# A change to a kernel

A Trainium2 kernel in raw Bass. Each change is traced through the code before it is run; then its result is given, and at the end why.

## The inputs

From the reference program:

~~~python
kernel_name = 'mk_dlrm_tower_d1_rec_r8_d1d704'
~~~

The reference program's inputs, by name, type and shape:

~~~text
dense_ctx: float32 [1024, 16]
ids: int32 [1024, 39]
tbl_0: float32 [1250, 16]
tbl_1: float32 [12500, 16]
tbl_2: float32 [1250, 16]
tbl_3: float32 [12500, 16]
tbl_4: float32 [12500, 16]
tbl_5: float32 [12500, 16]
tbl_6: float32 [125000, 16]
tbl_7: float32 [1000, 16]
tbl_8: float32 [1250, 16]
tbl_9: float32 [12500, 16]
tbl_10: float32 [1000, 16]
tbl_11: float32 [1000, 16]
tbl_12: float32 [125000, 16]
tbl_13: float32 [1250, 16]
tbl_14: float32 [12500, 16]
tbl_15: float32 [125000, 16]
tbl_16: float32 [12500, 16]
tbl_17: float32 [1250, 16]
tbl_18: float32 [12500, 16]
tbl_19: float32 [1000, 16]
tbl_20: float32 [12500, 16]
tbl_21: float32 [1250, 16]
tbl_22: float32 [125000, 16]
tbl_23: float32 [1000, 16]
tbl_24: float32 [1250, 16]
tbl_25: float32 [125000, 16]
tbl_26: float32 [1250, 16]
tbl_27: float32 [12500, 16]
tbl_28: float32 [12500, 16]
tbl_29: float32 [125000, 16]
tbl_30: float32 [12500, 16]
tbl_31: float32 [12500, 16]
tbl_32: float32 [12500, 16]
tbl_33: float32 [1000, 16]
tbl_34: float32 [1250, 16]
tbl_35: float32 [1000, 16]
tbl_36: float32 [1250, 16]
tbl_37: float32 [1250, 16]
tbl_38: float32 [12500, 16]
W_top1: float32 [272, 512]
b_top1: float32 [512]
W_top2: float32 [512, 256]
b_top2: float32 [256]
W_top3: float32 [256, 1]
L0_rec_W1: float32 [128, 39, 39]
L0_rec_b1: float32 [128]
L0_rec_W2: float32 [128, 128, 39]
L0_rec_b2: float32 [128]
~~~

## The kernel

This version passes the check below. Parts that the changes do not touch are left out, as marked.

~~~python
import itertools
from contextlib import ExitStack
import numpy as np
import concourse.bass as bass
from concourse import mybir
from concourse.alu_op_type import AluOpType as ALU
ACT = mybir.ActivationFunctionType
F32 = mybir.dt.float32
F32R = mybir.dt.float32r
I32 = mybir.dt.int32
P = 128
B, M, D = 1024, 39, 16
S = 128
CTX = 16
F1, F2 = 512, 256
BT = 32
Q = P // BT
DT = D // Q
N = DT * P
TILES = B // BT
PAIRS = 2 * TILES
LOOKUPS = -(-M // Q)
LOOKED = 8
SOON = 4
SHIFTS = (M + 1) // 2
ZP = 15
K1 = P
C1 = -(-(SHIFTS * M - ZP) // K1)
SPLIT = (0, 1, 2, 3, 4, 5)
ZH, ZW, ZL = 2 * M, 96, 112
ONE_H, ONE_L = ZH + ZP, ZW + ZP
MB = 4
MA = 12
MD = M - MA
D_BANKS = -(-MD // MB)
A_BANKS = -(-MA // MB)
D_LAST = 5
ORDER = "DDADDADDAD"
EARLY = 1
LATE = 4
SLOTS = len(ORDER)
TILE_SLOTS = 2 * SLOTS
RING = 3
assert ORDER.count("D") == D_BANKS and ORDER.count("A") == A_BANKS
BK_ACC1, BK_T = 6, 7
STT_PER_PAIR = 2 * MD + 2
ACT_PER_PAIR = 2 * MA
ADDS_PER_PAIR = A_BANKS + 3
LAST_ADDS = 4
LOOKUPS_FIRST, LOOKUPS_NEXT = 3 * LOOKUPS, 5
FIRST_TILES = 2
GROUPS = ((0, 512), (512, 960), (960, 1024))
def fields(kind, j):
    if kind == "D":
        return range(MB * j, min(MB * j + MB, MD))
    if kind == "L":
        return range(MB * (D_LAST + j), min(MB * (D_LAST + j) + MB, MD))
    return range(MD + MB * j, min(MD + MB * j + MB, M))
def d_banks(p):
    return D_LAST if p == PAIRS - 1 else D_BANKS
# ... lines 61 to 76 left out
BANK_SLOTS = bank_order()
BANKS = [bank for banks in BANK_SLOTS for bank in banks]
NTH = {bank: n for n, bank in enumerate(BANKS)}
LAST_BANKS = [2 * (n % RING) + sub for n in range(len(BANKS) - 3, len(BANKS)) for sub in range(2)]
TAIL_1, TAIL_2, TAIL_3 = (BK_ACC1, *LAST_BANKS[0:3]), LAST_BANKS[3:5], LAST_BANKS[5]
def stt_count(p, j):
    return p * STT_PER_PAIR + 2 * sum(len(fields("D", k)) for k in range(j + 1)) + 2 * (j == d_banks(p) - 1)
def act_count(p, j):
    return p * ACT_PER_PAIR + 2 * sum(len(fields("A", k)) for k in range(j + 1))
def last_count(j):
    return PAIRS * ACT_PER_PAIR + 2 * sum(len(fields("L", k)) for k in range(j + 1))
def layer1_steps(p, s):
    slot = SLOTS * p + s
    if 2 * slot <= C1:
        return [(1, v) for v in (2 * slot, 2 * slot + 1) if v <= C1]
    for t in range(2, TILES):
        at = TILE_SLOTS * (t - 2)
        first, apart = (15, 1) if t == 2 else (at + 11, 2) if t < SOON else (at + 6, 3)
        v, rest = divmod(slot - first, apart)
        if rest == 0 and 0 <= v <= C1:
            return [(t, v)]
    return []
def is_split(t, v):
    return t >= SOON and v in SPLIT
def splits(t, v):
    return sum(is_split(u, w) for u in range(t + 1) for w in range(C1) if (u, w) <= (t, v))
def split_after(p, j):
    slots = [s for s, kind in enumerate(ORDER) if kind == "D"] + [SLOTS]
    return [at for s in range(slots[j], slots[j + 1]) for at in layer1_steps(p, s) if is_split(*at)]
PUT_DVE, PUT_ACT = (0, 1), (2, 3)
def split_pair(t):
    return 2 * t - 4 if t < SOON else 2 * t - 5
SPLIT_IN = {split_pair(t): t for t in range(2, TILES)}
def turn_step(p, s):
    t = SPLIT_IN.get(p - 1)
    return t if t is not None and s == (3 if t == 2 else 0 if t < SOON else 4) else None
def lookups(p):
    return 7 if p < 6 else 6
def high_slots(p):
    return (6, 7) if p == 0 else (0, 1) if SPLIT_IN[p] < SOON else (3, 6)
def sums_step(p, s):
    return p // 2 - 1 if p % 2 == 0 and p and s == 5 else None
MLP_AT = {}
for g, tile, at in ((0, 17, (0, 8, 11, 14, 20, 28, 34)), (1, 30, (8, 11, 14, 17, 20, 23, 27))):
    for s, step in zip(at, [(1, c) for c in range(F1 // P)] + [(2, c) for c in range(F2 // P)] + [(3, 0)]):
        MLP_AT[TILE_SLOTS * tile + s] = (g, *step)
def mlp_step(p, s):
    return MLP_AT.get(SLOTS * p + s)
# ... lines 125 to 137 left out
STAGED = staging_uses()
STAGING = list(STAGED)
MLP_STEPS = [use[1:] for use in STAGING if use[0] == "mlp"]
def cin_tower(nc, table, ids_first, ids, first_row, w1a, w1b, fold, w2, b2, sel, ident, rows_sum, wt1, wt1c, bt1, wt2, bt2, wt3, ctx_t, out):
    with ExitStack() as stack:
        def sb(name, shape, dt=F32):
            return stack.enter_context(nc.sbuf_tensor(name, shape, dt))
        def sem(name):
            return stack.enter_context(nc.semaphore(name))
        ps = stack.enter_context(nc.psum_tensor("ps", [P, 8, N], F32))
        ids_sb = sb("ids_sb", [P, TILES, LOOKUPS], I32)
        first_row_sb = sb("first_row_sb", [P, LOOKUPS], I32)
        rows = sb("rows", [P, TILES, LOOKUPS], I32)
        looked = sb("looked", [P, LOOKED, LOOKUPS, D])
        e = sb("e", [P, TILES, M, DT])
        prod = sb("prod", [P, LOOKED, ZP * DT])
        e_hl = sb("e_hl", [P, LOOKED, P, DT])
        x0t = sb("x0t", [P, 2, N], F32R)
        sel_st = sb("sel_st", [2 * M, C1, K1])
        sel_r = sb("sel_r", [2 * M, C1, K1], F32R)
        ident_sb = sb("ident_sb", [P, P])
        rows_sum_sb = sb("rows_sum_sb", [P, BT])
        w1_sb = sb("w1_sb", [K1, C1 + 1, S])
# ... lines 161 to 181 left out
        xu = sb("xu", [S, 2 * BT])
        p1 = sb("p1", [S, B])
        p2t = sb("p2t", [S, B])
        bt1_sb = sb("bt1_sb", [P, F1 // P])
        bt2_sb = sb("bt2_sb", [P, F2 // P])
        wt1_sb = sb("wt1_sb", [P, 2, F1])
        wt1c_sb = sb("wt1c_sb", [CTX, F1])
        wt2_sb = sb("wt2_sb", [P, F1 // P, F2])
        wt3_sb = sb("wt3_sb", [P, F2 // P])
        ctx_sb = sb("ctx_sb", [CTX, B])
        hid1 = w2_st[:, 0:F1 // P * N].rearrange("p (c n) -> p c n", n=N)
        hid2 = w2_st[:, F1 // P * N:(F1 + F2) // P * N].rearrange("p (c n) -> p c n", n=N)
        y_sb = w2_st[0:1, (F1 + F2) // P * N:(F1 + F2) // P * N + B]
        s_ids = sem("s_ids")
        s_ids_all = sem("s_ids_all")
        s_sel = sem("s_sel")
        s_w1 = sem("s_w1")
        s_w2a = sem("s_w2a")
        s_w2d = sem("s_w2d")
        s_const = sem("s_const")
        s_mlpw = sem("s_mlpw")
        s_rows = sem("s_rows")
        s_look = [sem(f"s_look{t}") for t in range(TILES)]
        s_put = [sem(f"s_put{t}") for t in range(FIRST_TILES, TILES)]
        s_put_act = sem("s_put_act")
        s_put_dve = sem("s_put_dve")
        s_eh = sem("s_eh")
        s_el = sem("s_el")
        s_el_first = sem("s_el_first")
# ... lines 211 to 216 left out
        s_full = sem("s_full")
# ... lines 218 to 237 left out
        s_fsum = sem("s_fsum")
# ... lines 239 to 245 left out
        mlp_weights = ((wt1_sb[:], wt1), (wt1c_sb[:], wt1c), (wt2_sb[:], wt2), (wt3_sb[:], wt3), (bt1_sb[:], bt1),
                       (bt2_sb[:], bt2), (ctx_sb[:], ctx_t))
        def emb(p, sub, m):
            return e[:, p // 2, m, 2 * (p % 2) + sub:2 * (p % 2) + sub + 1]
        def put_in_place(t, k, q):
            return (e[q * BT:(q + 1) * BT, t, k:M:Q, :],
                    looked[k * BT:(k + 1) * BT, t % LOOKED, 0:len(range(k, M, Q)), q * DT:(q + 1) * DT])
        def wait_put(engine, t):
            if t < FIRST_TILES:
                engine.wait_ge(s_put_act, Q * len(PUT_ACT) * (t + 1))
                engine.wait_ge(s_put_dve, Q * len(PUT_DVE) * (t + 1))
            else:
                engine.wait_ge(s_put[t - FIRST_TILES], 16 * Q * Q)
        def multiplied_out(engine, t):
            wait_put(engine, t)
            if t >= LOOKED:
                engine.wait_ge(s_eh, 3 * (t - LOOKED + 1))
            x = [e[:, t, m:m + ZP, :].rearrange("p m d -> p (m d)") for m in (0, SHIFTS - 1)]
            engine.tensor_tensor(prod[:, t % LOOKED, :], *x, ALU.mult).then_inc(s_prod_first if t < FIRST_TILES else s_prod, 1)
        def low_parts(engine, t):
            done, hl = s_el_first if t < FIRST_TILES else s_el, e_hl[:, t % LOOKED, :, :].rearrange("p m d -> p (m d)")
            engine.wait_ge(s_eh, 3 * t + 1)
            engine.tensor_tensor(hl[:, M * DT:2 * M * DT], e[:, t, :, :].rearrange("p m d -> p (m d)"), hl[:, 0:M * DT],
                                 ALU.subtract).then_inc(done, 1)
            engine.wait_ge(s_eh, 3 * t + 2)
            engine.tensor_tensor(hl[:, ZL * DT:(ZL + ZP) * DT], prod[:, t % LOOKED, :], hl[:, ZH * DT:(ZH + ZP) * DT],
                                 ALU.subtract).then_inc(done, 1)
        def y_bank(n, sub, width):
            return ps[:, 2 * (n % RING) + sub, 0:width]
        def drained(n):
            kind, p, j = BANKS[n]
            if kind == "L":
                return s_fy, last_count(j)
            return (s_stt, stt_count(p, j)) if kind == "D" else (s_fy, act_count(p, j))
        P1_OPS = 4
        with nc.Block() as block:
            @block.sync
            def _(sp):
                sp.dma_start(ids_sb[:, 0:FIRST_TILES, :], ids_first).then_inc(s_ids, 16)
                sp.dma_start(first_row_sb[:], first_row).then_inc(s_ids, 16)
                for dst, src in ((w1_sb[:], w1a), (w1b_sb[:], w1b), (fold_sb[:], fold)):
                    sp.dma_start(dst, src).then_inc(s_w1, 16)
                sp.dma_start(sel_st[:], sel).then_inc(s_sel, 16)
                sp.dma_start(ids_sb[:, FIRST_TILES:TILES, :], ids).then_inc(s_ids_all, 16)
                for dst, src in constants:
                    sp.dma_start(dst, src).then_inc(s_const, 16)
                sp.dma_start(w2_st[:, MD * S:], w2[:, MD * S:]).then_inc(s_w2a, 16)
                sp.dma_start(w2_st[:, 0:MD * S], w2[:, 0:MD * S]).then_inc(s_w2d, 16)
                sp.wait_ge(s_look[0], 16 * LOOKUPS)
                for dst, src in mlp_weights:
                    sp.dma_start(dst, src).then_inc(s_mlpw, 16)
                for t in range(FIRST_TILES, TILES):
                    sp.wait_ge(s_look[t], 16 * LOOKUPS)
                    for k in range(Q):
                        for q in range(Q):
                            sp.dma_start(*put_in_place(t, k, q)).then_inc(s_put[t - FIRST_TILES], 16)
                sp.wait_ge(s_tail, 7)
                sp.dma_start(out, y_sb).then_inc(s_out, 16)
                sp.wait_ge(s_out, 16)
            @block.gpsimd
            def _(pool):
                def look_up(n):
                    t, j = divmod(n, LOOKUPS)
                    if j == 0 and t >= LOOKED:
                        wait_put(pool, t - LOOKED)
                    nc.gpsimd.indirect_dma_start(
                        looked[:, t % LOOKED, j, :], None, table, bass.IndirectOffsetOnAxis(rows[:, t, j:j + 1], 0)
                    ).then_inc(s_look[t], 16)
                def added(p, k, j, out, a, b):
                    pool.wait_ge(s_fy, act_count(p, j))
                    if k:
                        pool.wait_ge(s_fsum, ADDS_PER_PAIR * p + k)
                    nc.gpsimd.tensor_tensor(out, a, b, ALU.add).then_inc(s_fsum, 1)
                def first_fields(p):
                    f = fy[:, p % 2, :, 0, :]
                    added(p, 0, 0, f, f, b2_sb[:].rearrange("p (o s) -> p o s", o=1).to_broadcast([P, 2, S]))
                def middle_fields(p):
                    added(p, 1, 1, fy[:, p % 2, :, 0:4, :], fy[:, p % 2, :, 0:4, :], fy[:, p % 2, :, 4:8, :])
                def four_to_two(p, k, j, m):
                    added(p, k, j, fy[:, p % 2, :, m:m + 2, :], fy[:, p % 2, :, m:m + 2, :], fy[:, p % 2, :, m + 2:m + 4, :])
                def last_two(p):
                    added(p, 4, 2, fy[:, p % 2, :, 0:2, :], fy[:, p % 2, :, 0:2, :], fy[:, p % 2, :, 8:10, :])
                def whole_sum(p):
                    if p >= LATE + 2:
                        pool.wait_ge(s_stt, stt_count(p - 2, 0))
                    elif p >= 2:
                        pool.wait_ge(s_late, 2 * (p - 1))
                    added(p, 5, 2, fsum[:, p % 2, :, :], fy[:, p % 2, :, 0, :], fy[:, p % 2, :, 1, :])
                def last_sum():
                    p, h, n = PAIRS - 1, (PAIRS - 2) % 2, ADDS_PER_PAIR * PAIRS
                    pool.wait_ge(s_fy, last_count(0))
                    pool.wait_ge(s_fsum, n)
                    nc.gpsimd.tensor_tensor(fy[:, h, :, 0:2, :], fy[:, h, :, 0:2, :], fy[:, h, :, 2:4, :], ALU.add).then_inc(s_fsum, 1)
                    pool.wait_ge(s_fy, last_count(1))
                    pool.wait_ge(s_fsum, n + 1)
                    nc.gpsimd.tensor_tensor(fy[:, h, :, 0:2, :], fy[:, h, :, 0:2, :], fy[:, h, :, 4:6, :], ALU.add).then_inc(s_fsum, 1)
                    pool.wait_ge(s_fsum, n + 2)
                    nc.gpsimd.tensor_tensor(fy[:, h, :, 0, :], fy[:, h, :, 0, :], fy[:, h, :, 6, :], ALU.add).then_inc(s_fsum, 1)
                    pool.wait_ge(s_stt, stt_count(p - 1, 0))
                    pool.wait_ge(s_fsum, n + 3)
                    nc.gpsimd.tensor_tensor(fsum[:, h, :, :], fy[:, h, :, 0, :], fy[:, h, :, 1, :], ALU.add).then_inc(s_fsum, 1)
                def position_sum(t):
                    pool.wait_ge(s_x1, t + 1)
                    src, n = x1[:, t % 2, :], P1_OPS * t
                    for half, dst in ((2 * P, xs[:]), (P, xt[:]), (2 * BT, xu[:]), (BT, p1[:, t * BT:(t + 1) * BT])):
                        if n:
                            pool.wait_ge(s_p1, n)
                        nc.gpsimd.tensor_tensor(dst, src[:, 0:half], src[:, half:2 * half], ALU.add).then_inc(s_p1, 1)
                        src, n = dst, n + 1
                pool.wait_ge(s_rows, 1)
                for n in range(FIRST_TILES * LOOKUPS):
                    look_up(n)
                pool.wait_ge(s_rows, 2)
                for n in range(FIRST_TILES * LOOKUPS, LOOKUPS_FIRST):
                    look_up(n)
                pool.wait_ge(s_const, 16 * len(constants))
                first_fields(0)
                middle_fields(0)
# ... lines 364 to 372 left out
                for p in range(PAIRS):
# ... lines 374 to 377 left out
                    def look_ahead(count):
                        for k in itertools.islice(ahead, count):
                            look_up(k)
                    if mine_soon:
                        multiplied_out(nc.gpsimd, mine)
                    look_ahead(1)
                    if mine is not None and not mine_soon:
                        multiplied_out(nc.gpsimd, mine)
                    if then < PAIRS:
                        middle_fields(then)
                    look_ahead(1)
                    if mine_soon:
                        low_parts(nc.gpsimd, mine)
                    if then < PAIRS:
                        four_to_two(then, 2, 1, 0)
                    look_ahead(1)
                    if then < PAIRS:
                        four_to_two(then, 3, 2, 8)
# ... lines 396 to 403 left out
                    look_ahead(1)
                    if mine is not None and not mine_soon:
                        low_parts(nc.gpsimd, mine)
                    if p + 2 < PAIRS:
                        first_fields(p + 2)
                    look_ahead(lookups(p))
                last_sum()
            @block.scalar
            def _(act):
                def scaled_fields(p, j):
                    nth = NTH["A", p, j]
                    if j == 0 and p >= 2:
                        act.wait_ge(s_fsum, ADDS_PER_PAIR * (p - 1))
                    act.wait_ge(s_y, nth + 1)
                    for k, m in enumerate(fields("A", j)):
                        for sub in range(2):
                            nc.scalar.activation(fy[:, p % 2, sub, m - MD, :], ps[:, 2 * (nth % RING) + sub, k * S:(k + 1) * S],
                                                 ACT.Copy, scale=emb(p, sub, m)).then_inc(s_fy, 1)
                def last_scaled_fields(j):
                    p = PAIRS - 1
                    nth = NTH["L", p, j]
                    act.wait_ge(s_fsum, ADDS_PER_PAIR * p)
                    act.wait_ge(s_y, nth + 1)
                    for k, m in enumerate(fields("L", j)):
                        for sub in range(2):
                            nc.scalar.activation(fy[:, (p - 1) % 2, sub, m - MB * D_LAST, :],
                                                 ps[:, 2 * (nth % RING) + sub, k * S:(k + 1) * S],
                                                 ACT.Copy, scale=emb(p, sub, m)).then_inc(s_fy, 1)
                def turned(t):
                    act.wait_ge(s_full, STAGED["turn", t] + 1)
                    if t >= 2:
                        act.wait_ge(s_mm1, C1 * (t - 1))
                    nc.scalar.activation(x0t[:, t % 2, :], ps[:, BK_T, :], ACT.Copy).then_inc(s_x0t, 1)
                def square(t, v):
                    k = C1 * t + v
                    if t == 0:
                        act.wait_ge(s_rep0, v + 1)
                        src = ps[:, v, :]
                    else:
                        act.wait_ge(s_full, STAGED["expand", t, v] + 1)
                        src = ps[:, BK_T, :]
                    if k >= 2:
                        act.wait_ge(s_mm1, k - 1)
                    if is_split(t, v):
                        nc.scalar.activation(zh[:, k % 2, :], src, ACT.Square).then_inc(s_z1, 1)
                        nc.scalar.activation(src, src, ACT.Square).then_inc(s_sq, 1)
                    else:
                        nc.scalar.activation(z1[:, k % 2, :], src, ACT.Square).then_inc(s_z1, 1)
                def first_layer(t):
                    act.wait_ge(s_mm1, C1 * (t + 1))
                    if t >= 2:
                        act.wait_ge(s_y, NTH["D", 2 * (t - 2) + 1, D_BANKS - 1] + 1)
                    nc.scalar.activation(x1h[:, t % 2, :], ps[:, BK_ACC1, :], ACT.Relu).then_inc(s_x1h, 1)
                    if t >= 2:
                        act.wait_ge(s_p1, P1_OPS * (t - 1))
                    nc.scalar.activation(x1[:, t % 2, :], ps[:, BK_ACC1, :], ACT.Relu, scale=0.5).then_inc(s_x1, 1)
                def put(t):
                    act.wait_ge(s_look[t], 16 * LOOKUPS)
                    for k in PUT_ACT:
                        for q in range(Q):
                            nc.scalar.activation(*put_in_place(t, k, q), ACT.Copy).then_inc(s_put_act, 1)
                def high_part(t):
                    wait_put(act, t)
                    if t >= LOOKED:
                        act.wait_ge(s_full, STAGED["turn", t - LOOKED] + 1)
                    nc.scalar.activation(e_hl[:, t % LOOKED, 0:M, :].bitcast(F32R), e[:, t, :, :], ACT.Copy).then_inc(s_eh, 1)
                def products_high(t):
                    if t == 0:
                        act.wait_ge(s_ones, 1)
                    if t < FIRST_TILES:
                        act.wait_ge(s_prod_first, t + 1)
                    else:
                        act.wait_ge(s_prod, t - FIRST_TILES + 1)
                    src = prod[:, t % LOOKED, :].rearrange("p (m d) -> p m d", d=DT)
                    for row in (ZH, ZW):
                        nc.scalar.activation(e_hl[:, t % LOOKED, row:row + ZP, :].bitcast(F32R), src, ACT.Copy).then_inc(s_eh, 1)
                def sums_turned(t):
                    act.wait_ge(s_full, STAGED["sums", t] + 1)
                    nc.scalar.activation(p2t[:, t * BT:(t + 1) * BT], ps[:, BK_T, 0:BT], ACT.Copy).then_inc(s_p2t, 1)
                def mlp(g, layer, c):
                    lo, hi = GROUPS[g]
                    n = hi - lo
                    act.wait_ge(s_full, STAGED["mlp", g, layer, c] + 1)
                    if layer == 1:
                        nc.scalar.activation(hid1[:, c, 0:n], ps[:, BK_T, 0:n], ACT.Relu,
                                             bias=bt1_sb[:, c:c + 1]).then_inc(s_hid, 1)
                    elif layer == 2:
                        nc.scalar.activation(hid2[:, c, 0:n], ps[:, BK_T, 0:n], ACT.Relu,
                                             bias=bt2_sb[:, c:c + 1]).then_inc(s_hid, 1)
                    else:
                        nc.scalar.activation(y_sb[:, lo:hi], ps[0:1, BK_T, 0:n], ACT.Copy).then_inc(s_hid, 1)
                act.wait_ge(s_sel, 16)
                nc.scalar.activation(sel_r[:], sel_st[:], ACT.Copy).then_inc(s_selr, 1)
                act.wait_ge(s_fold, 1)
                nc.scalar.activation(w1_sb[0:M, 0, :], ps[0:M, BK_ACC1, 0:S], ACT.Copy).then_inc(s_w1ok, 1)
                nc.scalar.activation(wz[:], w1_sb[:, C1, :], ACT.Copy, scale=2.0).then_inc(s_wzh, 1)
                act.wait_ge(s_w2a, 16)
                nc.scalar.activation(w2h[:, MD * S:], w2_st[:, MD * S:], ACT.Copy, scale=0.5).then_inc(s_w2h, 1)
                act.wait_ge(s_w1ok, 1)
                nc.scalar.activation(w1h[:], w1_sb[:, 0:C1, :], ACT.Copy).then_inc(s_w1h, 1)
                put(0)
                high_part(0)
# ... lines 506 to 519 left out
                for p in range(PAIRS):
                    mine = SPLIT_IN.get(p)
                    for s in range(SLOTS):
# ... lines 523 to 532 left out
                            mlp(*step)
                        for kind, q, j in BANK_SLOTS[1 + SLOTS * p + s]:
                            if kind == "A":
                                scaled_fields(q, j)
                            elif kind == "L":
                                last_scaled_fields(j)
                        if mine is not None and s == high_slots(p)[0]:
                            high_part(mine)
                        if mine is not None and s == high_slots(p)[1]:
                            products_high(mine)
                sums_turned(TILES - 1)
                lo, hi = GROUPS[2]
                n = hi - lo
                for c in range(F1 // P):
                    act.wait_ge(s_tail_mm, c + 1)
                    nc.scalar.activation(hid1[:, c, 0:n], ps[:, TAIL_1[c], 0:n], ACT.Relu, bias=bt1_sb[:, c:c + 1]).then_inc(s_tail, 1)
                for c in range(F2 // P):
                    act.wait_ge(s_tail_mm, F1 // P + c + 1)
                    nc.scalar.activation(hid2[:, c, 0:n], ps[:, TAIL_2[c], 0:n], ACT.Relu,
                                         bias=bt2_sb[:, c:c + 1]).then_inc(s_tail, 1)
                act.wait_ge(s_tail_mm, F1 // P + F2 // P + 1)
                nc.scalar.activation(y_sb[:, lo:hi], ps[0:1, TAIL_3, 0:n], ACT.Copy).then_inc(s_tail, 1)
            @block.vector
            def _(dve):
                def put(t):
                    dve.wait_ge(s_look[t], 16 * LOOKUPS)
                    for k in PUT_DVE:
                        for q in range(Q):
                            nc.vector.tensor_copy(*put_in_place(t, k, q)).then_inc(s_put_dve, 1)
                def w2_low(cols):
                    nc.vector.scalar_tensor_tensor(w2l[:, cols], w2_st[:, cols], 0.5, w2h[:, cols], ALU.mult,
                                                   ALU.subtract).then_inc(s_w2l, 1)
                def square_low(t, v):
                    k = C1 * t + v
                    dve.wait_ge(s_sq, splits(t, v))
                    if k >= 2:
                        dve.wait_ge(s_mm1, k - 1)
                    nc.vector.tensor_tensor(zl[:, k % 2, :], ps[:, BK_T, :], zh[:, k % 2, :], ALU.subtract).then_inc(s_zl, 1)
                def first_layer_low(t):
                    dve.wait_ge(s_x1, t + 1)
                    nc.vector.scalar_tensor_tensor(x1l[:, t % 2, :], ps[:, BK_ACC1, :], 0.0, x1h[:, t % 2, :], ALU.max,
                                                   ALU.subtract).then_inc(s_x1l, 1)
                dve.wait_ge(s_ids, 2 * 16)
                row = first_row_sb[:].rearrange("p (o x) -> p o x", o=1)
                nc.vector.tensor_tensor(rows[:, 0:FIRST_TILES, :], ids_sb[:, 0:FIRST_TILES, :],
                                        row.to_broadcast([P, FIRST_TILES, LOOKUPS]), ALU.add).then_inc(s_rows, 1)
                nc.vector.memset(e_hl[:, :, ZH:P, :], 1.0).then_inc(s_ones, 1)
                dve.wait_ge(s_w1, 3 * 16)
                nc.vector.tensor_tensor(w1_sb[:], w1_sb[:], w1b_sb[:], ALU.add).then_inc(s_w1sum, 1)
                dve.wait_ge(s_ids_all, 16)
                nc.vector.tensor_tensor(rows[:, FIRST_TILES:TILES, :], ids_sb[:, FIRST_TILES:TILES, :],
                                        row.to_broadcast([P, TILES - FIRST_TILES, LOOKUPS]), ALU.add).then_inc(s_rows, 1)
                dve.wait_ge(s_wzh, 1)
                nc.vector.scalar_tensor_tensor(wz[ZW:ZL, :], w1_sb[ZW:ZL, C1, :], 2.0, wz[ZW:ZL, :], ALU.mult,
                                               ALU.subtract).then_inc(s_wz, 1)
                put(0)
                multiplied_out(nc.vector, 0)
                low_parts(nc.vector, 0)
                dve.wait_ge(s_w2h, 1)
                w2_low(slice(MD * S, M * S))
                dve.wait_ge(s_w2d, 16)
                nc.vector.tensor_scalar(w2h[:, 0:MD * S], w2_st[:, 0:MD * S], 0.5, None, ALU.mult).then_inc(s_w2h, 1)
                dve.wait_ge(s_w2h, 2)
                w2_low(slice(0, MD * S))
                dve.wait_ge(s_w1h, 1)
                nc.vector.tensor_tensor(w1l[:], w1_sb[:, 0:C1, :], w1h[:], ALU.subtract).then_inc(s_w1l, 1)
                first_layer_low(0)
                put(1)
                multiplied_out(nc.vector, 1)
                low_parts(nc.vector, 1)
                for p in range(PAIRS):
                    n = p * STT_PER_PAIR
                    last = d_banks(p) - 1
                    for j in range(last + 1):
                        nth = NTH["D", p, j]
                        dve.wait_ge(s_y, nth + 1)
                        for k, m in enumerate(fields("D", j)):
                            for sub in range(2):
                                if m == 0 and p >= LATE:
                                    dve.wait_ge(s_fsum, ADDS_PER_PAIR * (p + 1))
                                if n >= 2:
                                    dve.wait_ge(s_stt, n - 1)
                                y = ps[:, 2 * (nth % RING) + sub, k * S:(k + 1) * S]
                                if m == 0 and p < LATE:
                                    nc.vector.tensor_scalar(acc[:, sub, :], y, emb(p, sub, m), None, ALU.mult).then_inc(s_stt, 1)
                                    n += 1
                                    continue
                                nc.vector.scalar_tensor_tensor(
                                    acc[:, sub, :] if m < fields("D", last)[-1] else y, y, emb(p, sub, m),
                                    acc[:, sub, :] if m else fsum[:, p % 2, sub, :], ALU.mult, ALU.add).then_inc(s_stt, 1)
                                n += 1
                        if p % 2 == 0 and j == (3 if p else 5) and p // 2 + 1 < TILES:
                            first_layer_low(p // 2 + 1)
                        for at in split_after(p, j):
                            square_low(*at)
                    for sub in range(2):
                        x2 = ps[:, 2 * (nth % RING) + sub, k * S:(k + 1) * S]
                        if p < LATE:
                            dve.wait_ge(s_fsum, ADDS_PER_PAIR * (p + 1))
                            dve.wait_ge(s_stt, stt_count(p, last) - 3 + sub)
                            nc.vector.scalar_tensor_tensor(x2, x2, 0.0, fsum[:, p % 2, sub, :], ALU.add, ALU.add).then_inc(s_late, 1)
                            dve.wait_ge(s_late, 2 * p + sub + 1)
                        elif p == PAIRS - 1:
                            dve.wait_ge(s_fsum, ADDS_PER_PAIR * PAIRS + LAST_ADDS)
                            dve.wait_ge(s_stt, stt_count(p, last) - 3 + sub)
                            nc.vector.scalar_tensor_tensor(x2, x2, 0.0, fsum[:, (p - 1) % 2, sub, :], ALU.add, ALU.add).then_inc(s_late, 1)
                            dve.wait_ge(s_late, 2 * LATE + sub + 1)
                        mine = p2[:, p // 2 % 2, :]
                        dve.wait_ge(s_stt, n - 1 + sub)
                        if p % 2 or sub:
                            nc.vector.scalar_tensor_tensor(mine, x2, 0.0, mine, ALU.max, ALU.add).then_inc(s_stt, 1)
                        else:
                            if p >= 4:
                                dve.wait_ge(s_full, STAGED["sums", p // 2 - 2] + 1)
                            nc.vector.tensor_scalar(mine, x2, 0.0, None, ALU.max).then_inc(s_stt, 1)
                        n += 1
            @block.tensor
            def _(pe):
                def staging(use):
                    if STAGED[use]:
                        kind, *at = STAGING[STAGED[use] - 1]
                        if kind == "turn":
                            pe.wait_ge(s_x0t, at[0] + 1)
                        elif kind == "expand":
                            if is_split(*at):
                                pe.wait_ge(s_zl, splits(*at))
                            else:
                                pe.wait_ge(s_z1, C1 * at[0] + at[1] + 1)
                        elif kind == "sums":
                            pe.wait_ge(s_p2t, at[0] + 1)
                        else:
                            pe.wait_ge(s_hid, MLP_STEPS.index(tuple(at)) + 1)
                def turn(t):
                    pe.wait_ge(s_eh, 3 * t + 3)
                    if t < FIRST_TILES:
                        pe.wait_ge(s_el_first, 2 * t + 2)
                    else:
                        pe.wait_ge(s_el, 2 * (t - FIRST_TILES) + 2)
                    staging(("turn", t))
                    for d in range(DT):
                        mm = nc.tensor.transpose(ps[:, BK_T, d * P:(d + 1) * P],
                                                 e_hl[:, t % LOOKED, :, d], ident_sb[:])
                    mm.then_inc(s_full, 1)
                def expand(t, v):
                    if v == 0:
                        pe.wait_ge(s_x0t, t + 1)
                    if t == 0:
                        nc.tensor.matmul(ps[:, v, :], sel_r[:, v, :], x0t[0:2 * M, t % 2, :], start=True,
                                         stop=True).then_inc(s_rep0, 1)
                    else:
                        staging(("expand", t, v))
                        nc.tensor.matmul(ps[:, BK_T, :], sel_r[:, v, :], x0t[0:2 * M, t % 2, :], start=True,
                                         stop=True).then_inc(s_full, 1)
                def layer1_products(t):
                    if t:
                        pe.wait_ge(s_x1l, t)
                    nc.tensor.matmul(ps[:, BK_ACC1, :], wz[:], x0t[:, t % 2, :], start=True, stop=False)
                def layer1(t, v):
                    k = C1 * t + v
                    pe.wait_ge(s_z1, k + 1)
                    if is_split(t, v):
                        nc.tensor.matmul(ps[:, BK_ACC1, :], w1h[:, v, :], zh[:, k % 2, :], start=False, stop=False)
                        nc.tensor.matmul(ps[:, BK_ACC1, :], w1l[:, v, :], zh[:, k % 2, :], start=False, stop=False)
                        pe.wait_ge(s_zl, splits(t, v))
                        mm = nc.tensor.matmul(ps[:, BK_ACC1, :], w1h[:, v, :], zl[:, k % 2, :], start=False, stop=(v == C1 - 1))
                    else:
                        mm = nc.tensor.matmul(ps[:, BK_ACC1, :], w1_sb[:, v, :], z1[:, k % 2, :], start=False,
                                              stop=(v == C1 - 1))
                    mm.then_inc(s_mm1, 1)
                def layer1_at(t, v):
                    if v < C1:
                        expand(t, v)
                    if v:
                        layer1(t, v - 1)
                    else:
                        layer1_products(t)
# ... lines 709 to 728 left out
                def sums(t):
                    pe.wait_ge(s_stt, stt_count(2 * t + 1, d_banks(2 * t + 1) - 1))
                    staging(("sums", t))
                    mm = nc.tensor.matmul(ps[:, BK_T, 0:BT], p2[:, t % 2, :], rows_sum_sb[:], start=True, stop=True)
                    mm.then_inc(s_full, 1)
                def mlp(g, layer, c):
                    lo, hi = GROUPS[g]
                    f, y = slice(c * P, (c + 1) * P), ps[:, BK_T, 0:hi - lo]
                    if layer == 1:
                        if c == 0:
                            pe.wait_ge(s_mlpw, 16 * len(mlp_weights))
                            pe.wait_ge(s_p2t, hi // BT)
                            pe.wait_ge(s_p1, P1_OPS * hi // BT)
                        terms = [(wt1_sb[:, 0, f], p1[:, lo:hi]), (wt1_sb[:, 1, f], p2t[:, lo:hi]),
                                 (wt1c_sb[:, f], ctx_sb[:, lo:hi])]
                    elif layer == 2:
                        pe.wait_ge(s_hid, 7 * g + 4)
                        terms = [(wt2_sb[:, k, f], hid1[:, k, 0:hi - lo]) for k in range(F1 // P)]
                    else:
                        pe.wait_ge(s_hid, 7 * g + 6)
                        y = ps[0:1, BK_T, 0:hi - lo]
                        terms = [(wt3_sb[:, k:k + 1], hid2[:, k, 0:hi - lo]) for k in range(F2 // P)]
                    staging(("mlp", g, layer, c))
                    for k, (w, x) in enumerate(terms):
                        mm = nc.tensor.matmul(y, w, x, start=(k == 0), stop=(k == len(terms) - 1))
                    mm.then_inc(s_full, 1)
                pe.wait_ge(s_const, 16 * len(constants))
                pe.wait_ge(s_w1sum, 1)
                for v in range(C1):
# ... lines 758 to 782 left out
                        if step := mlp_step(p, s):
                            mlp(*step)
                lo, hi = GROUPS[2]
                n = hi - lo
                pe.wait_ge(s_p1, P1_OPS * TILES)
                pe.wait_ge(s_mlpw, 16 * len(mlp_weights))
                for c in range(F1 // P):
                    f = slice(c * P, (c + 1) * P)
                    if c == 1:
                        pe.wait_ge(*drained(len(BANKS) - 3))
                    elif c == 3:
                        pe.wait_ge(*drained(len(BANKS) - 2))
                    nc.tensor.matmul(ps[:, TAIL_1[c], 0:n], wt1_sb[:, 0, f], p1[:, lo:hi], start=True, stop=False)
                    nc.tensor.matmul(ps[:, TAIL_1[c], 0:n], wt1c_sb[:, f], ctx_sb[:, lo:hi], start=False, stop=False)
                sums(TILES - 1)
                pe.wait_ge(s_p2t, TILES)
                for c in range(F1 // P):
                    f = slice(c * P, (c + 1) * P)
                    nc.tensor.matmul(ps[:, TAIL_1[c], 0:n], wt1_sb[:, 1, f], p2t[:, lo:hi], start=False, stop=True).then_inc(s_tail_mm, 1)
                for c in range(F2 // P):
                    f = slice(c * P, (c + 1) * P)
# ... lines 804 to 808 left out
                for k in range(F2 // P):
                    pe.wait_ge(s_tail, F1 // P + k + 1)
                    mm = nc.tensor.matmul(ps[0:1, TAIL_3, 0:n], wt3_sb[:, k:k + 1], hid2[:, k, 0:n], start=(k == 0),
                                          stop=(k == F2 // P - 1))
                mm.then_inc(s_tail_mm, 1)
def pair_rows():
    n = np.arange(C1 * K1).reshape(C1, K1)
    n = n + ZP * (n >= (SHIFTS - 1) * M)
    shift, h = n // M, n % M
    return h, (h + shift) % M, shift, shift < SHIFTS
def selection():
    sel = np.zeros((2 * M, C1, K1), np.float32)
    h, m, _, there = pair_rows()
    for p in range(K1):
        for k in range(C1):
            if there[k, p]:
                sel[[h[k, p], m[k, p]], k, p] = 1
    sel[M:] = sel[:M]
    return sel
def kernel(**inputs):
# ... lines 829 to 837 left out
    for row in (ZH, ZW, ZL):
# ... lines 839 to 842 left out
    for row in (h, m):
        fold[pp, kk, row[kk, pp]] = np.where(shift[kk, pp] > 0, -1, 1)
    tables = [x[f"tbl_{f}"] for f in range(M)]
    ids = np.zeros((TILES, BT, LOOKUPS * Q), np.int32)
    ids[:, :, 0:M] = x["ids"].reshape(TILES, BT, M)
    ids = ids.reshape(TILES, BT, LOOKUPS, Q).transpose(3, 1, 0, 2).reshape(P, TILES, LOOKUPS)
    first_row = np.zeros(LOOKUPS * Q, np.int32)
    first_row[1:M] = list(itertools.accumulate(t.shape[0] for t in tables))[:-1]
    first_row = np.repeat(first_row.reshape(LOOKUPS, Q).T, BT, axis=0)
    arrays = {
        "ids_first": ids[:, 0:FIRST_TILES], "ids": ids[:, FIRST_TILES:], "first_row": first_row,
        "w1a": w1a, "w1b": w1b, "fold": fold,
        "w2": x["L0_rec_W2"].transpose(1, 2, 0).reshape(S, M * S),
        "b2": np.broadcast_to(x["L0_rec_b2"], (P, S)),
        "sel": selection(), "ident": np.eye(P, dtype=np.float32), "rows_sum": np.tile(np.eye(BT, dtype=np.float32), (Q, 1)),
        "wt1": x["W_top1"][:2 * S].reshape(2, S, F1).transpose(1, 0, 2), "wt1c": x["W_top1"][2 * S:],
        "bt1": x["b_top1"].reshape(F1 // P, P).T,
        "wt2": x["W_top2"].reshape(F1 // P, P, F2).transpose(1, 0, 2),
        "bt2": x["b_top2"].reshape(F2 // P, P).T,
        "wt3": x["W_top3"].reshape(F2 // P, P).T,
        "ctx_t": x["dense_ctx"].T,
    }
    nc = bacc.Bacc("TRN2", target_bir_lowering=False, num_devices=1)
    data, aps = {}, {}
    for name, a in {**arrays, "table": np.concatenate(tables)}.items():
        data[f"in_{name}"] = np.ascontiguousarray(a)
        aps[name] = nc.dram_tensor(f"in_{name}", a.shape, mybir.dt.from_np(a.dtype), kind="ExternalInput").ap()
    out = nc.dram_tensor("out_y", (B, 1), F32, kind="ExternalOutput").ap()
# ... lines 871 to 874 left out
~~~

## The check

Each version is built for the chip and then run in the instruction-level simulator with its race detector on. The run must end, and the outputs must be finite and agree with the reference within bounds. A version can fail by a data race, a semaphore race, a deadlock, NaN or inf, wrong values, a read of memory that it has not written, or a refusal by the build. The simulator fills memory that was never written with NaN and refuses most reads of bytes that still belong to an earlier tile.

## Change 1, to the kernel above

~~~diff
--- before.py
+++ after.py
@@ -12,6 +12,8 @@
 B, M, D = 1024, 39, 16
 S = 128
 CTX = 16
+CTX_ROWS = (0, 32, 64)
+CTX_K = CTX_ROWS[-1] + CTX
 F1, F2 = 512, 256
 BT = 32
 Q = P // BT
@@ -21,7 +23,8 @@
 PAIRS = 2 * TILES
 LOOKUPS = -(-M // Q)
 LOOKED = 8
-SOON = 4
+HELD = 4
+SOON = 6
 SHIFTS = (M + 1) // 2
 ZP = 15
 K1 = P
@@ -37,7 +40,7 @@
 D_LAST = 5
 ORDER = "DDADDADDAD"
 EARLY = 1
-LATE = 4
+LATE = 7
 SLOTS = len(ORDER)
 TILE_SLOTS = 2 * SLOTS
 RING = 3
@@ -111,9 +114,10 @@
     t = SPLIT_IN.get(p - 1)
     return t if t is not None and s == (3 if t == 2 else 0 if t < SOON else 4) else None
 def lookups(p):
-    return 7 if p < 6 else 6
+    return 6 if p == 0 or p >= 4 else 5
 def high_slots(p):
-    return (6, 7) if p == 0 else (0, 1) if SPLIT_IN[p] < SOON else (3, 6)
+    return (6, 7) if p == 0 else (4, 5) if p == 2 else (1, 4) if SPLIT_IN[p] < SOON else (3, 6)
+CONTEXT_AT, CONTEXT_LOW = (14, 9), (16, 18)
 def sums_step(p, s):
     return p // 2 - 1 if p % 2 == 0 and p and s == 5 else None
 MLP_AT = {}
@@ -151,7 +155,7 @@
         looked = sb("looked", [P, LOOKED, LOOKUPS, D])
         e = sb("e", [P, TILES, M, DT])
         prod = sb("prod", [P, LOOKED, ZP * DT])
-        e_hl = sb("e_hl", [P, LOOKED, P, DT])
+        e_hl = sb("e_hl", [P, HELD, P, DT])
         x0t = sb("x0t", [P, 2, N], F32R)
         sel_st = sb("sel_st", [2 * M, C1, K1])
         sel_r = sb("sel_r", [2 * M, C1, K1], F32R)
@@ -185,10 +189,12 @@
         bt1_sb = sb("bt1_sb", [P, F1 // P])
         bt2_sb = sb("bt2_sb", [P, F2 // P])
         wt1_sb = sb("wt1_sb", [P, 2, F1])
-        wt1c_sb = sb("wt1c_sb", [CTX, F1])
+        wt1c_sb = sb("wt1c_sb", [CTX_K, F1])
+        wt1c_r = sb("wt1c_r", [CTX_K, F1], F32R)
         wt2_sb = sb("wt2_sb", [P, F1 // P, F2])
         wt3_sb = sb("wt3_sb", [P, F2 // P])
-        ctx_sb = sb("ctx_sb", [CTX, B])
+        ctx_sb = sb("ctx_sb", [CTX_K, B])
+        ctx_r = sb("ctx_r", [CTX_K, B], F32R)
         hid1 = w2_st[:, 0:F1 // P * N].rearrange("p (c n) -> p c n", n=N)
         hid2 = w2_st[:, F1 // P * N:(F1 + F2) // P * N].rearrange("p (c n) -> p c n", n=N)
         y_sb = w2_st[0:1, (F1 + F2) // P * N:(F1 + F2) // P * N + B]
@@ -200,6 +206,8 @@
         s_w2d = sem("s_w2d")
         s_const = sem("s_const")
         s_mlpw = sem("s_mlpw")
+        s_ctxh = sem("s_ctxh")
+        s_ctxl = sem("s_ctxl")
         s_rows = sem("s_rows")
         s_look = [sem(f"s_look{t}") for t in range(TILES)]
         s_put = [sem(f"s_put{t}") for t in range(FIRST_TILES, TILES)]
@@ -263,7 +271,7 @@
             x = [e[:, t, m:m + ZP, :].rearrange("p m d -> p (m d)") for m in (0, SHIFTS - 1)]
             engine.tensor_tensor(prod[:, t % LOOKED, :], *x, ALU.mult).then_inc(s_prod_first if t < FIRST_TILES else s_prod, 1)
         def low_parts(engine, t):
-            done, hl = s_el_first if t < FIRST_TILES else s_el, e_hl[:, t % LOOKED, :, :].rearrange("p m d -> p (m d)")
+            done, hl = s_el_first if t < FIRST_TILES else s_el, e_hl[:, t % HELD, :, :].rearrange("p m d -> p (m d)")
             engine.wait_ge(s_eh, 3 * t + 1)
             engine.tensor_tensor(hl[:, M * DT:2 * M * DT], e[:, t, :, :].rearrange("p m d -> p (m d)"), hl[:, 0:M * DT],
                                  ALU.subtract).then_inc(done, 1)
@@ -344,6 +352,18 @@
                     pool.wait_ge(s_stt, stt_count(p - 1, 0))
                     pool.wait_ge(s_fsum, n + 3)
                     nc.gpsimd.tensor_tensor(fsum[:, h, :, :], fy[:, h, :, 0, :], fy[:, h, :, 1, :], ALU.add).then_inc(s_fsum, 1)
+                def context_low():
+                    rows = slice(CTX_ROWS[1], CTX_ROWS[1] + CTX)
+                    pool.wait_ge(s_fsum, ADDS_PER_PAIR * (CONTEXT_LOW[0] + 2) + 1)
+                    pool.wait_ge(s_ctxh, 1)
+                    nc.gpsimd.tensor_tensor(ctx_r[rows, :], ctx_sb[rows, :], ctx_r[rows, :], ALU.subtract).then_inc(s_ctxl, 1)
+                    pool.wait_ge(s_ctxl, 1)
+                def context_weights_low():
+                    rows = slice(CTX_ROWS[2], CTX_ROWS[2] + CTX)
+                    pool.wait_ge(s_fsum, ADDS_PER_PAIR * (CONTEXT_LOW[1] + 2) + 1)
+                    pool.wait_ge(s_ctxh, 2)
+                    nc.gpsimd.tensor_tensor(wt1c_r[rows, :], wt1c_sb[rows, :], wt1c_r[rows, :], ALU.subtract).then_inc(s_ctxl, 1)
+                    pool.wait_ge(s_ctxl, 2)
                 def position_sum(t):
                     pool.wait_ge(s_x1, t + 1)
                     src, n = x1[:, t % 2, :], P1_OPS * t
@@ -383,10 +403,12 @@
                     look_ahead(1)
                     if mine is not None and not mine_soon:
                         multiplied_out(nc.gpsimd, mine)
+                    if p == 2:
+                        low_parts(nc.gpsimd, mine)
                     if then < PAIRS:
                         middle_fields(then)
                     look_ahead(1)
-                    if mine_soon:
+                    if mine_soon and p != 2:
                         low_parts(nc.gpsimd, mine)
                     if then < PAIRS:
                         four_to_two(then, 2, 1, 0)
@@ -407,6 +429,10 @@
                     if p + 2 < PAIRS:
                         first_fields(p + 2)
                     look_ahead(lookups(p))
+                    if p == CONTEXT_LOW[0]:
+                        context_low()
+                    elif p == CONTEXT_LOW[1]:
+                        context_weights_low()
                 last_sum()
             @block.scalar
             def _(act):
@@ -464,9 +490,9 @@
                             nc.scalar.activation(*put_in_place(t, k, q), ACT.Copy).then_inc(s_put_act, 1)
                 def high_part(t):
                     wait_put(act, t)
-                    if t >= LOOKED:
-                        act.wait_ge(s_full, STAGED["turn", t - LOOKED] + 1)
-                    nc.scalar.activation(e_hl[:, t % LOOKED, 0:M, :].bitcast(F32R), e[:, t, :, :], ACT.Copy).then_inc(s_eh, 1)
+                    if t >= HELD:
+                        act.wait_ge(s_full, STAGED["turn", t - HELD] + 1)
+                    nc.scalar.activation(e_hl[:, t % HELD, 0:M, :].bitcast(F32R), e[:, t, :, :], ACT.Copy).then_inc(s_eh, 1)
                 def products_high(t):
                     if t == 0:
                         act.wait_ge(s_ones, 1)
@@ -476,7 +502,11 @@
                         act.wait_ge(s_prod, t - FIRST_TILES + 1)
                     src = prod[:, t % LOOKED, :].rearrange("p (m d) -> p m d", d=DT)
                     for row in (ZH, ZW):
-                        nc.scalar.activation(e_hl[:, t % LOOKED, row:row + ZP, :].bitcast(F32R), src, ACT.Copy).then_inc(s_eh, 1)
+                        nc.scalar.activation(e_hl[:, t % HELD, row:row + ZP, :].bitcast(F32R), src, ACT.Copy).then_inc(s_eh, 1)
+                def context_high():
+                    act.wait_ge(s_mlpw, 16 * len(mlp_weights))
+                    nc.scalar.activation(ctx_r[:], ctx_sb[:], ACT.Copy).then_inc(s_ctxh, 1)
+                    nc.scalar.activation(wt1c_r[:], wt1c_sb[:], ACT.Copy).then_inc(s_ctxh, 1)
                 def sums_turned(t):
                     act.wait_ge(s_full, STAGED["sums", t] + 1)
                     nc.scalar.activation(p2t[:, t * BT:(t + 1) * BT], ps[:, BK_T, 0:BT], ACT.Copy).then_inc(s_p2t, 1)
@@ -536,6 +566,8 @@
                                 scaled_fields(q, j)
                             elif kind == "L":
                                 last_scaled_fields(j)
+                        if (p, s) == CONTEXT_AT:
+                            context_high()
                         if mine is not None and s == high_slots(p)[0]:
                             high_part(mine)
                         if mine is not None and s == high_slots(p)[1]:
@@ -671,7 +703,7 @@
                     staging(("turn", t))
                     for d in range(DT):
                         mm = nc.tensor.transpose(ps[:, BK_T, d * P:(d + 1) * P],
-                                                 e_hl[:, t % LOOKED, :, d], ident_sb[:])
+                                                 e_hl[:, t % HELD, :, d], ident_sb[:])
                     mm.then_inc(s_full, 1)
                 def expand(t, v):
                     if v == 0:
@@ -737,10 +769,11 @@
                     if layer == 1:
                         if c == 0:
                             pe.wait_ge(s_mlpw, 16 * len(mlp_weights))
+                            pe.wait_ge(s_ctxl, 2)
                             pe.wait_ge(s_p2t, hi // BT)
                             pe.wait_ge(s_p1, P1_OPS * hi // BT)
                         terms = [(wt1_sb[:, 0, f], p1[:, lo:hi]), (wt1_sb[:, 1, f], p2t[:, lo:hi]),
-                                 (wt1c_sb[:, f], ctx_sb[:, lo:hi])]
+                                 (wt1c_r[:, f], ctx_r[:, lo:hi])]
                     elif layer == 2:
                         pe.wait_ge(s_hid, 7 * g + 4)
                         terms = [(wt2_sb[:, k, f], hid1[:, k, 0:hi - lo]) for k in range(F1 // P)]
@@ -786,6 +819,7 @@
                 n = hi - lo
                 pe.wait_ge(s_p1, P1_OPS * TILES)
                 pe.wait_ge(s_mlpw, 16 * len(mlp_weights))
+                pe.wait_ge(s_ctxl, 2)
                 for c in range(F1 // P):
                     f = slice(c * P, (c + 1) * P)
                     if c == 1:
@@ -793,7 +827,7 @@
                     elif c == 3:
                         pe.wait_ge(*drained(len(BANKS) - 2))
                     nc.tensor.matmul(ps[:, TAIL_1[c], 0:n], wt1_sb[:, 0, f], p1[:, lo:hi], start=True, stop=False)
-                    nc.tensor.matmul(ps[:, TAIL_1[c], 0:n], wt1c_sb[:, f], ctx_sb[:, lo:hi], start=False, stop=False)
+                    nc.tensor.matmul(ps[:, TAIL_1[c], 0:n], wt1c_r[:, f], ctx_r[:, lo:hi], start=False, stop=False)
                 sums(TILES - 1)
                 pe.wait_ge(s_p2t, TILES)
                 for c in range(F1 // P):
@@ -849,18 +883,21 @@
     first_row = np.zeros(LOOKUPS * Q, np.int32)
     first_row[1:M] = list(itertools.accumulate(t.shape[0] for t in tables))[:-1]
     first_row = np.repeat(first_row.reshape(LOOKUPS, Q).T, BT, axis=0)
+    wt1c, ctx_t = np.zeros((CTX_K, F1), np.float32), np.zeros((CTX_K, B), np.float32)
+    for row in CTX_ROWS:
+        wt1c[row:row + CTX], ctx_t[row:row + CTX] = x["W_top1"][2 * S:], x["dense_ctx"].T
     arrays = {
         "ids_first": ids[:, 0:FIRST_TILES], "ids": ids[:, FIRST_TILES:], "first_row": first_row,
         "w1a": w1a, "w1b": w1b, "fold": fold,
         "w2": x["L0_rec_W2"].transpose(1, 2, 0).reshape(S, M * S),
         "b2": np.broadcast_to(x["L0_rec_b2"], (P, S)),
         "sel": selection(), "ident": np.eye(P, dtype=np.float32), "rows_sum": np.tile(np.eye(BT, dtype=np.float32), (Q, 1)),
-        "wt1": x["W_top1"][:2 * S].reshape(2, S, F1).transpose(1, 0, 2), "wt1c": x["W_top1"][2 * S:],
+        "wt1": x["W_top1"][:2 * S].reshape(2, S, F1).transpose(1, 0, 2), "wt1c": wt1c,
         "bt1": x["b_top1"].reshape(F1 // P, P).T,
         "wt2": x["W_top2"].reshape(F1 // P, P, F2).transpose(1, 0, 2),
         "bt2": x["b_top2"].reshape(F2 // P, P).T,
         "wt3": x["W_top3"].reshape(F2 // P, P).T,
-        "ctx_t": x["dense_ctx"].T,
+        "ctx_t": ctx_t,
     }
     nc = bacc.Bacc("TRN2", target_bir_lowering=False, num_devices=1)
     data, aps = {}, {}
~~~

### Trace

1. Hunks in order.
- `CTX_ROWS = (0, 32, 64)`, `CTX_K` = 80.
- `HELD = 4` is new; `SOON` 4→6 (feeds `layer1_steps`, `is_split`, `split_pair`, `turn_step`, `high_slots`).
- `LATE` 4→7 (`s_late`, `s_fsum`, `s_stt` waits).
- `lookups` and `high_slots` are retimed; `CONTEXT_AT` = (14, 9), `CONTEXT_LOW` = (16, 18).
- `e_hl` goes from 8 slots to 4.
- `wt1c_sb` and `ctx_sb` grow to 80 partitions; F32R tensors `wt1c_r` and `ctx_r` are new.
- `s_ctxh`, `s_ctxl` are new.
- `low_parts`, `high_part`, `products_high` and `turn` index `e_hl` by `t % HELD`.
- Pool gains `context_low` and `context_weights_low`; `low_parts` moves earlier at p = 2.
- ACT gains `context_high`.
- PE waits on `s_ctxl` ≥ 2 and reads `wt1c_r`, `ctx_r`.
- The host repeats the weights and context at rows 0, 32 and 64, zeros elsewhere.

2. Space. `e_hl` frees 4×128×4×4 = 8192 B per partition. `wt1c_r` adds 2048 B and `ctx_r` 4096 B. The net is −2048 B, so no overflow.

3. Context arithmetic. After ACT's copies every row holds the rounded high part. Rows 0–15 give Wh·ch. Rows 32–47 of `ctx_r` become low, giving Wh·cl. Rows 64–79 of `wt1c_r` become low, giving Wl·ch. Gap rows are DMA-loaded zeros, copied whole by `ctx_r[:]`, so every byte is written before PE reads it. K = 80 on both operands, from partition 0. Pool operands are all SBUF, 16 partitions starting at 32 or 64. The F32R matmul joins a group of fp32 matmuls in one bank; `layer1_products` likewise opens `BK_ACC1` with F32R `x0t`, and accumulation is fp32 in PSUM. Whether the builder accepts a Pool `tensor_tensor` with an F32R output, the Trainium skill does not say. This stays an open risk.

4. Context ordering. `context_high` waits for `s_mlpw` = 112, all seven DMAs. ACT increments `s_ctxh` to 1 (ctx), then 2 (weights). The Trainium skill, "PSUM — Partial Sum Buffer", states that ScalarE's queue is strict FIFO and that engine-attached increments fire on completion. Pool waits for 1, then 2. `s_fsum` ≥ 6·18+1 = 109 is reached by `first_fields(18)`, issued in iteration 16 just above. That matches, given `whole_sum(then)` in the left-out lines 396–403; likewise 121 at p = 18. `pool.wait_ge(s_ctxl, 1)` separates the two increments. The first MLP step is at slot 340, pair 34. Pool iteration 18 needs only banks of pairs up to about 20, so PE's new wait forms no cycle. ACT at (14, 9) needs only DMAs issued after `s_look[0]`.

5. New schedule. `split_pair`: t=2→0, 3→2, 4→4, 5→6, 6→7, 7→9, 8→11. Global slots:
- turn: t2 13, t3 30, t4 50, t5 70, t6 84, t7 104, t8 124.
- `layer1_steps` first slot: t2 15, t3 31, t4 51 (to 63), t5 71 (to 83), t6 86 (to 104), t7 106.
- C1 = ⌈765/128⌉ = 6.

Each turn precedes its v = 0 and no two tiles claim a slot. Slot 104 holds turn(7) and (6, 6), which uses only `BK_ACC1`. The old t≥4 tiles already had this pattern, `at+24`. `splits` counts follow `is_split` on all engines. `staging_uses`, `bank_order` and `layer2` are left out.

6. `e_hl` reuse, ACT side. `high_part(t)` waits for `STAGED["turn", t-4] + 1`. Slots: high_part(4) at 41 against turn(0); (6) at 73 against turn(2) at 13; (7) at 93 against 30; (8) at 113 against 50. All are far earlier, so there is no cycle. `products_high(t)` follows on the same FIFO queue. The Pool's low writes wait for `s_eh` ≥ 3t+1, so they come after ACT's wait on the turn.

7. A finer question: ACT's `products_high` writes rows ZW..ZW+14 (96–110). `low_parts` writes rows 39–77 and 112–126. These are disjoint. The memset ones in rows 93–95, 111 and 127 are never overwritten, and all four slots are set once. `prod` keeps 8 slots with its `s_eh` wait unchanged.

8. Cycles between ACT and Pool. ACT's `products_high(t)` waits on Pool's `s_prod`. Pool's `low_parts` waits on ACT's `s_eh`.
- p = 2, t = 3: high at slots 4 and 5. Pool runs `multiplied_out(3)`, then `low_parts(3)` before `middle_fields(then)`. The low part needs ACT at slot 25. ACT's A banks before then wait on `s_fsum` ≥ 6(q−1) at j = 0. For q = 3 that is 12, pairs 0 and 1 complete. Pool has finished those by the end of iteration 1 whether `then` is p or p+1, and `first_fields(p + 2)` implies p+1. The move keeps `middle_fields(3)`, which needs `act_count(3, 1)`, from standing in front of it.
- p = 4, t = 4: high at slots 1 and 4. Pool does `multiplied_out(4)` first, then `middle_fields(5)`, then `low_parts(4)`. turn(4) is at slot 50. `middle_fields(5)` needs A bank (5, 1) issued by PE before the turn at slot 50, or PE stalls for ever. In the passing code p = 2 had this same order, with turn(3) at slot 30 and `middle_fields(3)` first. So A bank (q, 1) precedes slot 10q there. The offset for pairs 5 and 7 depends on `bank_order`, which is left out. In the steady state, `low_parts(mine)` comes after `four_to_two(then, 3, 2, 8)`, with the turn at slot 4 of the next pair. That shows A(q, 2) by slot 10q+4, and with `ORDER` spacing A(q, 1) about three slots earlier, near the boundary. `scaled_fields(5, 0)` needs `s_fsum` ≥ 24, met in iteration 2 or 3. The printed lines show no cycle, but this margin is thin.

9. Lookup supply. Tiles 0–2 take 30 lookups and `LOOKUPS_NEXT` adds 5. Each iteration calls `look_ahead` with at least four singles plus `lookups(p)`. If these draw from one iterator, supply exceeds need. If `ahead` is a per-iteration slice of `lookups(p)`, the totals are 41, 46, 51, 56 after p = 0..3, then +6 each.
- t=3 at p=2 needs 40.
- t=4 at p=4 needs 50; has 56.
- t=5 at p=6 needs 60; has 68.
- t=6 at p=7 needs 70; has 74.
- t=7 at p=9 needs 80; has 86.

After that supply is 12 per tile against 10. `look_up` waits on `wait_put(t − 8)` before reusing a slot, and SP's puts depend only on `s_look`. No starvation.

10. `LATE` = 7. DVE increments `s_late` twice for each of p = 0..6, reaching 14. The last pair waits for 2·7+sub+1 = 15, 16, which is consistent. `whole_sum(p)` overwrites `fsum[p % 2]`. For p = 2..8 it waits for `s_late` ≥ 2(p−1), covering pair p−2 ≤ 6; at p = 8 that is 14. For p ≥ 9 it waits for `stt_count(p − 2, 0)`, where pair 7 and later read `fsum` at m = 0. The boundary lines up on both sides.

11. Weighing. No race, unwritten read or miscount appears in the printed lines. The riskiest new access is Pool's in-place write to `ctx_r[32:48]`. It is closed by `pool.wait_ge(s_ctxh, 1)` before it and `pe.wait_ge(s_ctxl, 2)` after it. Remaining risks are a build refusal of the F32R Pool output and a cycle at slots 50 and 70 that depends on unseen bank order. The forecast is a pass.

Verdict before the run: it passes the check (chance of passing: 66 in 100).

### Result

The version failed with a data race.

~~~text
RaceCondition: Serialization hazard (Pool instruction with Q7 core 2 reading SBUF partitions 32-47 then Pool instruction with Q7 core 0 reading SBUF partitions 32-47): the earlier instruction completes at semaphore $122 >= 160 and engine Pool has only waited for $122 >= 0 when the current instruction issues; two Q7 cores both reading, or both writing, the same 16 SBUF partitions at the same time can corrupt data and hang the Pool engine (seen on trn2 hardware). Make the Pool engine wait for the earlier instruction's completion before it issues the current one.
Earlier instruction:
I-1355 :  PL DMACopy out=[dt.float32@looked_set+624:[[1280, 128], [1, 16]]] in=[dt.float32@in_table_set:[[16, 958250], [1, 16]], dt.int32@rows_set+119:[[320, 128], [1, 1]], R[Pool_last_index_1353]] queue=qPoolDynamic mode=Copy oob_is_err=True cce_op=AluOpType.bypass single_packet=False ant_dge_precooked=False  update:S[s_look11]+=16
Current instruction:
I-1472 :  PL TensorTensor wait:S[s_ctxh]>=1 out=[dt.float32r@ctx_r_set+32768:[[1024, 16], [1, 1024]]] in=[dt.float32@ctx_sb_set+32768:[[1024, 16], [1, 1024]], dt.float32r@ctx_r_set+32768:[[1024, 16], [1, 1024]]] op=AluOpType.subtract  update:S[s_ctxl]++1
~~~

## Trying a fix

The earlier instruction is `look_up` for tile 11, j = 9 (`rows` offset 119 = 11·10 + 9); the 160 it completes at is 16·10 on `s_look11`. A lookup spans 128 partitions, so core 2 reads 32-47. The current one is `context_low`: its operands start at `CTX_ROWS[1]` = 32, and Q7 cores count from the start partition, so core 0 reads 32-47. Its waits on `s_fsum` and `s_ctxh` do not cover tile 11's lookups, and Pool has waited for 0 of `s_look11`. The added line with `ctx_r[rows, :]` on `nc.gpsimd` set this off; `context_weights_low` repeats it at 64. A repair must wait for every outstanding lookup or keep offset operands off Pool. Later lookups are likely in flight too, under partly hidden counts, so VectorE is the surer place for both subtractions.

~~~diff
--- before.py
+++ after.py
@@ -353,16 +353,4 @@
                     pool.wait_ge(s_fsum, n + 3)
                     nc.gpsimd.tensor_tensor(fsum[:, h, :, :], fy[:, h, :, 0, :], fy[:, h, :, 1, :], ALU.add).then_inc(s_fsum, 1)
-                def context_low():
-                    rows = slice(CTX_ROWS[1], CTX_ROWS[1] + CTX)
-                    pool.wait_ge(s_fsum, ADDS_PER_PAIR * (CONTEXT_LOW[0] + 2) + 1)
-                    pool.wait_ge(s_ctxh, 1)
-                    nc.gpsimd.tensor_tensor(ctx_r[rows, :], ctx_sb[rows, :], ctx_r[rows, :], ALU.subtract).then_inc(s_ctxl, 1)
-                    pool.wait_ge(s_ctxl, 1)
-                def context_weights_low():
-                    rows = slice(CTX_ROWS[2], CTX_ROWS[2] + CTX)
-                    pool.wait_ge(s_fsum, ADDS_PER_PAIR * (CONTEXT_LOW[1] + 2) + 1)
-                    pool.wait_ge(s_ctxh, 2)
-                    nc.gpsimd.tensor_tensor(wt1c_r[rows, :], wt1c_sb[rows, :], wt1c_r[rows, :], ALU.subtract).then_inc(s_ctxl, 1)
-                    pool.wait_ge(s_ctxl, 2)
                 def position_sum(t):
                     pool.wait_ge(s_x1, t + 1)
@@ -430,8 +418,4 @@
                         first_fields(p + 2)
                     look_ahead(lookups(p))
-                    if p == CONTEXT_LOW[0]:
-                        context_low()
-                    elif p == CONTEXT_LOW[1]:
-                        context_weights_low()
                 last_sum()
             @block.scalar
@@ -679,4 +663,10 @@
                             nc.vector.tensor_scalar(mine, x2, 0.0, None, ALU.max).then_inc(s_stt, 1)
                         n += 1
+                    if p in CONTEXT_LOW:
+                        which = CONTEXT_LOW.index(p)
+                        whole, rounded = ((ctx_sb, ctx_r), (wt1c_sb, wt1c_r))[which]
+                        part = slice(CTX_ROWS[1 + which], CTX_ROWS[1 + which] + CTX)
+                        dve.wait_ge(s_ctxh, 2)
+                        nc.vector.tensor_tensor(rounded[part, :], whole[part, :], rounded[part, :], ALU.subtract).then_inc(s_ctxl, 1)
             @block.tensor
             def _(pe):
~~~

No printed Pool compute instruction then starts above partition 0, so this core mismatch is gone at both places. VectorE waits for both ScalarE copies and raises `s_ctxl` to 2, which TensorE still awaits. Both inputs of each subtraction start in one quadrant. The new wait at pair 16 needs ScalarE past slot 149, which should be long done, so a cycle is unlikely. No SBUF is added. The chief risk is a separate fault in the retimed schedule or in the context matmul that this stop hid. Chance of passing: 84 in 100.

The patched version passed the check.

The run confirms that both subtractions may stand on VectorE with these waits; it was in the simulator, not on a chip. The patch cures the fault: no Q7 core runs them any more. The first also waits for `s_ctxh` ≥ 2 where 1 covers its operand, slightly more order than needed. The same slip at partition 64 is mended too, but no run tested that part alone.

## Why change 1 failed

The deciding rule comes from the message: two Q7 cores may not both read, or both write, the same 16 partitions at the same time. Before the change, the printed Pool operands all spanned 128 partitions from 0, which likely kept each core on its own partitions, even beside a lookup with no wait between. The message says that such an overlap can corrupt data and hang Pool on trn2.

The trace in hindsight. Step 3 noted "Pool operands are all SBUF, 16 partitions starting at 32 or 64" and never asked which Q7 core serves an operand that does not start at partition 0. Step 4 checked that `s_fsum` ≥ 109 is reachable, but did not ask what it orders. It names `first_fields(18)`, and no wait on `s_look` stands between that and `context_low()`.

Pool does wait for a tile's lookups through `wait_put`, but `SPLIT_IN` puts tile 10 at p = 15 and tile 11 at p = 17. If Pool's `mine`, which is set in left-out lines, follows `SPLIT_IN` as ScalarE's printed one does, that wait comes too late for tile 11 at p = 16. The message agrees: Pool had waited for 0 of `s_look11`.

Step 11's "No race" is false. It also called the access to `ctx_r[32:48]` closed by the waits on `s_ctxh` and `s_ctxl`, but neither holds the subtraction back until tile 11's lookups complete. The build refusal that step 3 left open did not occur: the subtraction was built with a float32r output. Step 7 omitted rows 78–92, also written by `products_high`; they are disjoint too. The cycle suspected in step 8 did not appear in the simulator: the patched version keeps that schedule. The counts of steps 5, 6 and 10 hold.

To carry over. When a change puts a Pool instruction among others with a different start partition, work out which Q7 core serves each group of 16 partitions in each, indirect DMAs included. Where an earlier instruction that may still be in flight and a later one use different cores on the same group, and both read or both write it, find a wait that holds the later one back until the earlier one has completed. This applies whichever of the two starts above partition 0.
